# Third filter of the second layer taken from the split ring item, resident tiles moved earlier in hops 1 and 2, and loads split per tile for the first two chunks

A Trainium2 kernel in raw Bass, reviewed for correctness before it was run.

## The reference

~~~python
import numpy as np
import jax
import jax.numpy as jnp
def _softmax(x, axis=-1):
    return jax.nn.softmax(x, axis=axis)
def _gelu(x):
    return jax.nn.gelu(x, approximate=True)
def _silu(x):
    return jax.nn.silu(x)
def _sigmoid(x):
    return jax.nn.sigmoid(x)
def _layernorm(x, axis=-1, eps=1e-05):
    m = jnp.mean(x, axis=axis, keepdims=True)
    v = jnp.var(x, axis=axis, keepdims=True)
    return (x - m) / jnp.sqrt(v + eps)
def _scatter_add(tgt, idx, src, axis=0):
    return tgt.at[idx].add(src)
def _segment_sum(src, seg, n):
    return jax.ops.segment_sum(src, seg, n)
kernel_name = 'mk_adj_resnorm_d2_adj_r2_2b12ed'
def setup_inputs(seed: int=0):
    np.random.seed(seed)
    _w = jnp.asarray
    def _rec_inputs():
        import jax
        import jax.numpy as jnp
        _gk = jax.random.key(seed)
        x = -0.000929 + 1 * jax.random.normal(jax.random.fold_in(_gk, 1), (2048, 128), jnp.float32)
        _w = (1.0 + jnp.arange(2048, dtype=jnp.float32)) ** (-0.5)
        _w = _w / _w.mean()
        _pij = jnp.clip(0.000976562 * _w[:, None] * _w[None, :], 0.0, 1.0)
        _a = jax.random.uniform(jax.random.fold_in(_gk, 2), (2048, 2048)) < _pij
        _a = jnp.logical_or(_a, jnp.eye(2048, dtype=bool))
        _af = _a.astype(jnp.float32)
        _af = _af * jax.random.uniform(jax.random.fold_in(_gk, 3), (2048, 2048), jnp.float32, 0.05, 1)
        adj = _af
        return (x, adj)
    x, adj = _rec_inputs()
    def _L0_gnn_setup():
        import jax, jax.numpy as jnp
        import numpy as np
        N = 4096
        D = 128
        key = jax.random.key(seed)
        kx, ka, kw1, kw2 = jax.random.split(key, 4)
        x = jax.random.normal(kx, (N, D), dtype=jnp.float32)
        A = jax.random.uniform(ka, (N, N), dtype=jnp.float32)
        s = 0.05
        W1 = jax.random.normal(kw1, (D, D), dtype=jnp.float32) * s
        b1 = jnp.zeros((D,), dtype=jnp.float32)
        W2 = jax.random.normal(kw2, (D, D), dtype=jnp.float32) * s
        b2 = jnp.zeros((D,), dtype=jnp.float32)
        return {'x': x, 'A': A, 'W1': W1, 'b1': b1, 'W2': W2, 'b2': b2}
    _L0_gnn_all = _L0_gnn_setup()
    _L0_gnn_in = {k: v for k, v in _L0_gnn_all.items() if k in ('W1', 'b1', 'W2', 'b2')}
    del _L0_gnn_all
    def _L1_gnn_setup():
        import jax, jax.numpy as jnp
        import numpy as np
        N = 4096
        F_IN = 128
        FILTERS = 128
        EDGE_PROB = 0.004
        key = jax.random.key(seed)
        k_x, k_a, k_w1, k_w2, k_w3 = jax.random.split(key, 5)
        x = jax.random.normal(k_x, (N, F_IN), dtype=jnp.float32)
        A = (jax.random.uniform(k_a, (N, N)) < EDGE_PROB).astype(jnp.float32)
        scale = 1.0 / np.sqrt(F_IN)
        W1 = jax.random.normal(k_w1, (F_IN, FILTERS), dtype=jnp.float32) * scale
        W2 = jax.random.normal(k_w2, (F_IN, FILTERS), dtype=jnp.float32) * scale
        W3 = jax.random.normal(k_w3, (F_IN, FILTERS), dtype=jnp.float32) * scale
        return {'x': x, 'A': A, 'W1': W1, 'W2': W2, 'W3': W3}
    _L1_gnn_all = _L1_gnn_setup()
    _L1_gnn_in = {k: v for k, v in _L1_gnn_all.items() if k in ('W1', 'W2', 'W3')}
    del _L1_gnn_all
    return {'x': x, 'adj': adj, 'L0_gnn_W1': _L0_gnn_in['W1'], 'L0_gnn_b1': _L0_gnn_in['b1'], 'L0_gnn_W2': _L0_gnn_in['W2'], 'L0_gnn_b2': _L0_gnn_in['b2'], 'L1_gnn_W1': _L1_gnn_in['W1'], 'L1_gnn_W2': _L1_gnn_in['W2'], 'L1_gnn_W3': _L1_gnn_in['W3']}
def reference(x, adj, L0_gnn_W1, L0_gnn_b1, L0_gnn_W2, L0_gnn_b2, L1_gnn_W1, L1_gnn_W2, L1_gnn_W3):
    import jax
    import jax.numpy as jnp
    def _L0_gnn_ref(x, A, W1, b1, W2, b2):
        import jax, jax.numpy as jnp
        import numpy as np
        N = 4096
        D = 128
        h = jax.nn.relu(jnp.matmul(A, jnp.matmul(x, W1)) + b1)
        h = jax.nn.relu(jnp.matmul(A, jnp.matmul(h, W2)) + b2)
        return h
    def _L1_gnn_ref(x, A, W1, W2, W3):
        import jax, jax.numpy as jnp
        import numpy as np
        N = 4096
        F_IN = 128
        FILTERS = 128
        EDGE_PROB = 0.004
        A2 = A @ A
        A3 = A2 @ A
        f1 = A @ x @ W1
        f2 = A2 @ x @ W2
        f3 = A3 @ x @ W3
        return (f1 + f2 + f3) / 3.0
    x = _layernorm(x + _L0_gnn_ref(x, adj, L0_gnn_W1, L0_gnn_b1, L0_gnn_W2, L0_gnn_b2), axis=-1)
    x = _layernorm(x + _L1_gnn_ref(x, adj, L1_gnn_W1, L1_gnn_W2, L1_gnn_W3), axis=-1)
    return x
_drawn_inputs = setup_inputs
def setup_inputs(seed=0):
    import zlib
    import numpy as np
    out = dict(_drawn_inputs(seed))
    spreads = {'L0_gnn_b1': (0.0, 0.1), 'L0_gnn_b2': (0.0, 0.1)}
    factors = {}
    for name, (base, spread) in spreads.items():
        noise = np.random.default_rng([zlib.crc32(name.encode()), seed]).standard_normal(out[name].shape)
        drawn = base * np.exp(spread * noise) if base else spread * noise
        out[name] = jnp.asarray(drawn.astype(out[name].dtype))
    for name, factor in factors.items():
        out[name] = (out[name] * factor).astype(out[name].dtype)
    return out
~~~

## The kernel before

This version passed the check below.

~~~python
from contextlib import ExitStack
import concourse.bass as bass
from concourse import mybir
P = 128
N = 2048
D = 128
TILES = N // P
CHUNK = 512
CHUNKS = N // CHUNK
TPC = CHUNK // P
GROUPS = 4
STREAMED = TILES // GROUPS - 1
BLOCKS = GROUPS * STREAMED
RING = 4
HOPS = 5
NORMED = (1, 4)
HALVES = 2
EPS = 1e-5
WIDE = TILES
LIFTS = {0: 0, 2: 1, 3: 2}
X_GROUPS = ((0, 1), (1, 4), (4, 8), (8, 12), (12, 16))
WARM = 9
FIRST = 3
IN_FLIGHT = 16
F32 = mybir.dt.float32
F32R = mybir.dt.float32r
ALU = mybir.AluOpType
ACT = mybir.ActivationFunctionType
W2, B1, B2 = 0, D, D + 1
V3 = B2 + 1
PARAMS = V3 + D
TURNS = {0: ((0, 4), (1, 4)) * 4,
         1: ((0, 12), (1, 4), (0, 4), (1, 12)),
         2: ((0, 8), (1, 8), (0, 4), (1, 4), (0, 4), (1, 4))}
WIDE_AFTER = {(0, 1): 8, (2, 0): 9, (2, 1): 11}
def tile_order(hop):
    order, done = [], [0] * CHUNKS
    for c, count in TURNS.get(hop, ((0, TILES), (1, TILES))) + ((2, TILES), (3, TILES)):
        order += [(hop, c, done[c] + t) for t in range(count)]
        done[c] += count
    return order
def all_steps():
    order = [step for hop in range(HOPS) for step in tile_order(hop)]
    after = {order.index((hop, c, TILES - 1)) + WIDE_AFTER.get((hop, c), 5): (hop, c, WIDE)
             for hop in LIFTS for c in range(CHUNKS)}
    steps = []
    for at, step in enumerate(order):
        steps.append(step)
        if at in after:
            steps.append(after[at])
    return steps
STEPS = all_steps()
def streamed(k):
    return k % (STREAMED + 1) != STREAMED
def end_of(hop, c):
    return STEPS.index((hop, c, TILES - 1)) + 1
def post_step(hop, c):
    if hop == 0:
        return STEPS.index((hop, c, WIDE)) + 4
    return end_of(hop, c) + (8 if (hop, c) == (2, 1) else 4)
BEFORE = [0]
for _, _, _k in STEPS:
    BEFORE.append(BEFORE[-1] + streamed(_k))
ITEMS = BEFORE[-1]
CLOSE = {"stats": (1, 3), "moments": (2, 4), "apply": (4, 5, 7, 8), "high": 9, "low": 10}
WIDELY = {"stats": (2, 6), "moments": (4, 8), "apply": (7, 8, 10, 11), "high": 12, "low": 14}
OVERHANG = 12
LIFT_PARTS = {(0, 2, 0): 1, (1, 2, 0): 2}
def item_of(hop, c):
    return BEFORE[STEPS.index((hop, c, WIDE))]
def evacuations(n):
    return [(hop, c) for hop in range(HOPS) for c in range(CHUNKS) if (hop, c) != (HOPS - 1, CHUNKS - 1)
            and (item_of(hop, c) + 1 if hop == 0 else BEFORE[end_of(hop, c)]) + RING == n]
def norm_plan(hop, c):
    return CLOSE if hop == HOPS - 1 or c == CHUNKS - 1 else WIDELY
def norms(n, part, at=None):
    return [(hop, c) for later in range(OVERHANG + RING) for hop, c in posts(n, later) if hop in NORMED
            and later == (norm_plan(hop, c)[part] if at is None else norm_plan(hop, c)[part][at])]
def posts(n, later):
    return [(hop, c) for hop in range(HOPS) for c in range(CHUNKS)
            if (hop, c) != (HOPS - 1, CHUNKS - 1) and BEFORE[post_step(hop, c)] + RING + later == n]
def graph_layers(nc: bass.Bass, a_t, x_rows, params, lifts, out_rows):
    with ExitStack() as ctx:
        place = [1152]
        def sb(name, shape, dt=F32):
            at = place[0]
            size = 4
            for n in shape[1:]:
                size *= n
            place[0] += (size + 31) // 32 * 32
            return nc.alloc_sbuf_tensor_at(name, shape, dt, offset=at)
        def psum(name, shape, dt=F32):
            return ctx.enter_context(nc.psum_tensor(name, shape, dt))
        def sem(name):
            return ctx.enter_context(nc.semaphore(name))
        adj = sb("adj", [P, CHUNKS, BLOCKS, CHUNK])
        resident_high = sb("resident_high", [P, CHUNKS, GROUPS, CHUNK], F32R)
        resident_raw = nc.alloc_sbuf_tensor_at("resident_raw", [P, CHUNKS, GROUPS, CHUNK], F32, offset=place[0])
        resident_low = sb("resident_low", [P, CHUNKS, GROUPS, CHUNK], F32R)
        ring_high = sb("ring_high", [P, RING, CHUNK], F32R)
        ring_low = sb("ring_low", [P, RING, CHUNK], F32R)
        operand_high = sb("operand_high", [P, 2, TILES, D], F32R)
        operand_low = sb("operand_low", [P, 2, TILES, D], F32R)
        nodes = sb("nodes", [P, TILES, D])
        chunk_t = sb("chunk_t", [P, CHUNK])
        par = sb("par", [P, PARAMS])
        lift_high = sb("lift_high", [P, len(LIFTS), D], F32R)
        lift_raw = nc.alloc_sbuf_tensor_at("lift_raw", [P, len(LIFTS), D], F32, offset=place[0])
        lift_low = sb("lift_low", [P, len(LIFTS), D], F32R)
        ident = sb("ident", [P, P])
        stats = sb("stats", [P, TPC, 6])
        moments = sb("moments", [P, TPC, 2])
        variance = sb("variance", [P, TPC])
        neg_mean = sb("neg_mean", [P, TPC])
        exponent = sb("exponent", [P, TPC])
        rstd = sb("rstd", [P, TPC])
        shift = sb("shift", [P, TPC])
        filters = psum("filters", [P, CHUNKS, CHUNK])
        pair = psum("pair", [P, 2, CHUNK])
        turned = psum("turned", [P, TPC, D])
        weighted = psum("weighted", [P, TPC, D])
        adj_in = [[sem(f"adj_in{c}_{n}") for n in range(BLOCKS)] for c in range(CHUNKS)]
        resident_in = [[sem(f"resident_in{c}_{j}") for j in range(GROUPS)] for c in range(CHUNKS)]
        x_in = [sem(f"x_in{g}") for g in range(len(X_GROUPS))]
        layer_0_in = sem("layer_0_in")
        lifts_in = sem("lifts_in")
        layer_1_in = sem("layer_1_in")
        warm_ready = sem("warm_ready")
        ident_zero = sem("ident_zero")
        ident_ready = sem("ident_ready")
        high_ready = sem("high_ready")
        low_ready = sem("low_ready")
        high_used = sem("high_used")
        low_used = sem("low_used")
        resident_high_ready = sem("resident_high_ready")
        resident_low_ready = sem("resident_low_ready")
        lift_high_ready = sem("lift_high_ready")
        lift_low_ready = sem("lift_low_ready")
        chunk_summed = sem("chunk_summed")
        chunk_evacuated = sem("chunk_evacuated")
        post_multiplied = sem("post_multiplied")
        operand_high_ready = sem("operand_high_ready")
        operand_low_ready = sem("operand_low_ready")
        residual_added = sem("residual_added")
        stats_ready = sem("stats_ready")
        moments_ready = sem("moments_ready")
        mean_ready = sem("mean_ready")
        variance_ready = sem("variance_ready")
        exponent_ready = sem("exponent_ready")
        rstd_ready = sem("rstd_ready")
        shift_ready = sem("shift_ready")
        normalised = sem("normalised")
        last_normalised = sem("last_normalised")
        out_stored = sem("out_stored")
        block = ctx.enter_context(nc.Block())
        half_tiles = TPC // HALVES
        last_hop_groups = [slice(c * TPC, (c + 1) * TPC) for c in range(CHUNKS - 1)]
        last_hop_groups += [slice(t, t + half_tiles) for t in range(TILES - TPC, TILES, half_tiles)]
        last_banks = [weighted, turned]
        halves = [slice(h * half_tiles, (h + 1) * half_tiles) for h in range(HALVES)]
        whole_groups = len(NORMED) * CHUNKS - 1
        def sums_of(hop, c):
            if hop in (0, 1, 4):
                return filters[:, c, :]
            if hop == 2:
                return filters[:, 3, :] if c == 2 else pair[:, c % 3, :]
            return pair[:, (c + 1) % 2, :]
        def operands(hop, c):
            return len(X_GROUPS) + hop * CHUNKS + c + 1
        def residuals(hop, c):
            return NORMED.index(hop) * CHUNKS + c + 1
        def half_of(hop, c, half):
            return (residuals(hop, c) - 1) * HALVES + half
        def alone(c, k):
            return c < 2 and k < 2 * TPC
        def arrival(c, k):
            j, i = k // (STREAMED + 1), k % (STREAMED + 1)
            if i == STREAMED:
                return resident_in[c][j]
            return adj_in[c][j * STREAMED + (i if alone(c, k) else 0)]
        def residents(c, k):
            order = tile_order(0)
            return sum(not streamed(tile) for _, _, tile in order[:order.index((0, c, k)) + 1])
        def sets(hop):
            return 1 if hop == 0 else 2
        def lift_set(n):
            return slice(0, 1) if n == 1 else slice(1, len(LIFTS))
        @block.sync
        def _(sp):
            def load(c, k):
                j, i = k // (STREAMED + 1), k % (STREAMED + 1)
                if i == STREAMED:
                    sp.dma_start(resident_raw[:, c, j, :], a_t[c, :, k, :]).then_inc(arrival(c, k), 16)
                elif alone(c, k):
                    sp.dma_start(adj[:, c, j * STREAMED + i, :], a_t[c, :, k, :]).then_inc(arrival(c, k), 16)
                elif i == 0:
                    group = slice(j * STREAMED, (j + 1) * STREAMED)
                    sp.dma_start(adj[:, c, group, :], a_t[c, :, k:k + STREAMED, :]).then_inc(arrival(c, k), 16)
            def load_x(g):
                part = slice(*X_GROUPS[g])
                sp.dma_start(nodes[:, part, :], x_rows[:, part, :]).then_inc(x_in[g], 16)
            load_x(0)
            load_x(1)
            tiles = [(c, k) for hop, c, k in tile_order(0)]
            for n, (c, k) in enumerate(tiles):
                if n < FIRST:
                    continue
                for g, (first, _) in enumerate(X_GROUPS):
                    if g > 1 and (c, k) == (0, first):
                        load_x(g)
                if n >= IN_FLIGHT:
                    sp.wait_ge(arrival(*tiles[n - IN_FLIGHT]), 16)
                load(c, k)
                if n == 24:
                    sp.dma_start(lift_raw[:, lift_set(1), :], lifts[:, lift_set(1), :]).then_inc(lifts_in, 16)
                    sp.dma_start(par[:, W2:V3], params[:, W2:V3]).then_inc(layer_0_in, 16)
            sp.dma_start(lift_raw[:, lift_set(2), :], lifts[:, lift_set(2), :]).then_inc(lifts_in, 16)
            sp.dma_start(par[:, V3:], params[:, V3:]).then_inc(layer_1_in, 16)
            for n, tiles in enumerate(last_hop_groups):
                if n < CHUNKS - 1:
                    sp.wait_ge(normalised, (CHUNKS + n + 1) * TPC)
                else:
                    sp.wait_ge(last_normalised, n - CHUNKS + 2)
                sp.dma_start(out_rows[:, tiles, :], nodes[:, tiles, :]).then_inc(out_stored, 16)
            sp.wait_ge(out_stored, 16 * len(last_hop_groups))
        @block.gpsimd
        def _(pool):
            nc.gpsimd.memset(ident[:], 0.0).then_inc(ident_zero, 1)
            pool.wait_ge(ident_zero, 1)
            nc.gpsimd.affine_select(out=ident[:], in_=ident[:], compare_op=ALU.not_equal, fill=1.0, base=0,
                                    pattern=[[-1, P]], channel_multiplier=1).then_inc(ident_ready, 1)
            nc.gpsimd.memset(exponent[:], -0.5).then_inc(exponent_ready, 1)
            pool.wait_ge(exponent_ready, 1)
            for m in range((whole_groups + 1) * HALVES):
                n, half = m // HALVES, m % HALVES
                part = halves[half]
                if n:
                    pool.wait_ge(normalised, (n - 1) * TPC + (half + 1) * half_tiles)
                pool.wait_ge(variance_ready, m + 1)
                nc.gpsimd.tensor_tensor(rstd[:, part], variance[:, part], exponent[:, part], ALU.pow
                                        ).then_inc(rstd_ready, 1)
                if n < whole_groups:
                    pool.wait_ge(rstd_ready, m + 1)
                    pool.wait_ge(mean_ready, m + 1)
                    nc.gpsimd.tensor_tensor(shift[:, part], neg_mean[:, part], rstd[:, part], ALU.mult
                                            ).then_inc(shift_ready, 1)
        @block.tensor
        def _(pe):
            def bank_free(hop, c):
                if hop in (0, 2, 3) and c > 0:
                    pe.wait_ge(operand_low_ready, operands(hop, c - 1))
                elif hop in NORMED and c > 0:
                    pe.wait_ge(residual_added, residuals(hop, c - 1))
                elif hop == 2:
                    pe.wait_ge(residual_added, CHUNKS)
            def post(hop, c):
                pe.wait_ge(chunk_evacuated, hop * CHUNKS + c + 1)
                if (hop, c) == (1, 0):
                    pe.wait_ge(ident_ready, 1)
                elif (hop, c) == (3, 0):
                    pe.wait_ge(layer_1_in, 16)
                elif (hop, c) == (0, 0):
                    pe.wait_ge(layer_0_in, 16)
                bank_free(hop, c)
                for t in range(TPC):
                    tile = chunk_t[:, t * P:(t + 1) * P]
                    if hop in (0, 3):
                        w = V3 if hop else W2
                        last = nc.tensor.matmul(weighted[:, t, :], tile, par[:, w:w + D], start=True, stop=True)
                    else:
                        last = nc.tensor.transpose(turned[:, t, :], tile, ident[:])
                last.then_inc(post_multiplied, 1)
            def tile_products(hop, c, k, n):
                j, i = k // (STREAMED + 1), k % (STREAMED + 1)
                if k == WIDE:
                    bank = filters[:, c, :] if hop else pair[:, c % 2, :]
                    y_high, y_low = lift_high[:, LIFTS[hop], :], lift_low[:, LIFTS[hop], :]
                    first, last = hop < 3, hop == 0
                    if c == 0 and hop < 3:
                        pe.wait_ge(lift_low_ready, sets(hop))
                else:
                    bank = sums_of(hop, c)
                    y_high, y_low = operand_high[:, hop % 2, k, :], operand_low[:, hop % 2, k, :]
                    first, last = k == 0 and hop != 4, k == TILES - 1
                if i < STREAMED:
                    a_high, a_low = ring_high[:, n % RING, :], ring_low[:, n % RING, :]
                    pe.wait_ge(high_ready, n + 1)
                else:
                    a_high, a_low = resident_high[:, c, j, :], resident_low[:, c, j, :]
                    if hop == 0:
                        pe.wait_ge(resident_high_ready, residents(c, k))
                nc.tensor.matmul(bank, y_low, a_high, start=first, stop=False)
                used = nc.tensor.matmul(bank, y_high, a_high, start=False, stop=False)
                if i < STREAMED:
                    used.then_inc(high_used, 1)
                    pe.wait_ge(low_ready, n + 1)
                elif hop == 0:
                    pe.wait_ge(resident_low_ready, residents(c, k))
                used = nc.tensor.matmul(bank, y_high, a_low, start=False, stop=last)
                if i < STREAMED:
                    used.then_inc(low_used, 1)
                if k == TILES - 1:
                    used.then_inc(chunk_summed, 1)
            def warm():
                nc.tensor.matmul(turned[:, 0, :], chunk_t[:, 0:P], chunk_t[:, 0:P], start=True, stop=True)
            pe.wait_ge(warm_ready, 1)
            for _ in range(WARM):
                warm()
            n = 0
            for at, (hop, c, k) in enumerate(STEPS):
                for h in range(HOPS):
                    for chunk in range(CHUNKS):
                        if (h, chunk) != (HOPS - 1, CHUNKS - 1) and post_step(h, chunk) == at:
                            post(h, chunk)
                if hop == 0 and c == 0:
                    for g, (first, _) in enumerate(X_GROUPS):
                        if first == k:
                            pe.wait_ge(operand_low_ready, g + 1)
                elif c == 0 and k % TPC == 0 and k != WIDE:
                    pe.wait_ge(operand_low_ready, operands(hop - 1, k // TPC))
                tile_products(hop, c, k, n)
                n += streamed(k)
                if at < FIRST:
                    warm()
            pe.wait_ge(residual_added, residuals(HOPS - 1, CHUNKS - 2))
            for half in range(HALVES):
                bank = last_banks[half]
                tiles = last_hop_groups[CHUNKS - 1 + half]
                nc.tensor.matmul(bank[:, 0:half_tiles, :], ident[:], nodes[:, tiles, :], start=True, stop=False)
                pe.wait_ge(chunk_evacuated, HOPS * CHUNKS + half)
                for t in range(half_tiles):
                    k = half * half_tiles + t
                    last = nc.tensor.matmul(bank[:, t, :], chunk_t[:, k * P:(k + 1) * P], ident[:],
                                            start=False, stop=(t == half_tiles - 1))
                last.then_inc(post_multiplied, 1)
        @block.scalar
        def _(act):
            def evacuate(hop, c):
                if hop == 0:
                    act.wait_ge(low_used, item_of(hop, c) + 1)
                else:
                    act.wait_ge(chunk_summed, hop * CHUNKS + c + 1)
                if hop or c:
                    act.wait_ge(post_multiplied, hop * CHUNKS + c)
                if hop < 2:
                    if (hop, c) == (0, 0):
                        act.wait_ge(layer_0_in, 16)
                    b = B2 if hop else B1
                    source = sums_of(hop, c) if hop else pair[:, c % 2, :]
                    nc.scalar.activation(chunk_t[:], source, ACT.Relu, bias=par[:, b:b + 1]).then_inc(chunk_evacuated, 1)
                elif hop < 4:
                    nc.scalar.activation(chunk_t[:], sums_of(hop, c), ACT.Copy).then_inc(chunk_evacuated, 1)
                else:
                    nc.scalar.activation(chunk_t[:], sums_of(hop, c), ACT.Copy, scale=1.0 / 3.0
                                         ).then_inc(chunk_evacuated, 1)
            def operand_tiles(hop, c):
                part = slice(c * TPC, (c + 1) * TPC)
                if hop == 1:
                    act.wait_ge(normalised, (c + 1) * TPC)
                    source = nodes[:, part, :]
                else:
                    act.wait_ge(post_multiplied, hop * CHUNKS + c + 1)
                    source = turned[:] if hop == 2 else weighted[:]
                nc.scalar.activation(operand_high[:, (hop + 1) % 2, part, :], source, ACT.Copy
                                     ).then_inc(operand_high_ready, 1)
            def x_tiles(g):
                part = slice(*X_GROUPS[g])
                act.wait_ge(x_in[g], 16)
                nc.scalar.activation(operand_high[:, 0, part, :], nodes[:, part, :], ACT.Copy
                                     ).then_inc(operand_high_ready, 1)
            def lift_part(n):
                act.wait_ge(lifts_in, 16 * n)
                nc.scalar.activation(lift_high[:, lift_set(n), :], lift_raw[:, lift_set(n), :], ACT.Copy
                                     ).then_inc(lift_high_ready, 1)
            def norm_apply(hop, c, t):
                tile = nodes[:, c * TPC + t, :]
                if t % half_tiles == 0:
                    act.wait_ge(shift_ready, half_of(hop, c, t // half_tiles) + 1)
                nc.scalar.activation(tile, tile, ACT.Identity, bias=shift[:, t:t + 1], scale=rstd[:, t:t + 1]
                                     ).then_inc(normalised, 1)
            def visits(n):
                for hop, c in evacuations(n):
                    evacuate(hop, c)
                for hop, c in posts(n, 0):
                    if hop in (0, 2, 3):
                        operand_tiles(hop, c)
                for t in range(TPC):
                    for hop, c in norms(n, "apply", t):
                        norm_apply(hop, c, t)
                for hop, c in norms(n, "high"):
                    if hop == 1:
                        operand_tiles(hop, c)
            for k in range(FIRST):
                act.dma_start(adj[:, 0, k, :], a_t[0, :, k, :]).then_inc(adj_in[0][k], 16)
            n = 0
            for hop, c, k in STEPS:
                j, i = k // (STREAMED + 1), k % (STREAMED + 1)
                if hop == 0 and c == 0:
                    for g, (first, _) in enumerate(X_GROUPS):
                        if first == k:
                            x_tiles(g)
                if (hop, c, k) in LIFT_PARTS:
                    lift_part(LIFT_PARTS[hop, c, k])
                if i < STREAMED:
                    visits(n)
                    if n >= RING:
                        act.wait_ge(high_used, n - RING + 1)
                        act.wait_ge(low_ready, n - RING + 1)
                    if k == WIDE:
                        act.wait_ge(chunk_summed, hop * CHUNKS + c + 1)
                        source = sums_of(hop, c)
                    else:
                        if hop == 0:
                            act.wait_ge(arrival(c, k), 16)
                        source = adj[:, c, j * STREAMED + i, :]
                    nc.scalar.activation(ring_high[:, n % RING, :], source, ACT.Copy).then_inc(high_ready, 1)
                    n += 1
                elif hop == 0:
                    act.wait_ge(arrival(c, k), 16)
                    nc.scalar.activation(resident_high[:, c, j, :], resident_raw[:, c, j, :], ACT.Copy
                                         ).then_inc(resident_high_ready, 1)
            for n in range(ITEMS, ITEMS + OVERHANG):
                visits(n)
            act.wait_ge(chunk_summed, HOPS * CHUNKS)
            act.wait_ge(post_multiplied, HOPS * CHUNKS - 1)
            for half in range(HALVES):
                part = slice(half * half_tiles * P, (half + 1) * half_tiles * P)
                nc.scalar.activation(chunk_t[:, part], filters[:, CHUNKS - 1, part], ACT.Copy, scale=1.0 / 3.0
                                     ).then_inc(chunk_evacuated, 1)
        @block.vector
        def _(dve):
            def residual(hop, c):
                group = nodes[:, c * TPC:(c + 1) * TPC, :]
                dve.wait_ge(post_multiplied, hop * CHUNKS + c + 1)
                if (hop, c) == (4, 0):
                    dve.wait_ge(normalised, CHUNKS * TPC)
                nc.vector.tensor_tensor(group, turned[:], group, ALU.add).then_inc(residual_added, 1)
            def norm_stats(hop, c, half, rows):
                for t in range(half_tiles):
                    last = nc.vector.bn_stats(stats[:, half * half_tiles + t, :], rows[:, t, :])
                last.then_inc(stats_ready, 1)
            def norm_moments(hop, c, half):
                m = half_of(hop, c, half)
                part = halves[half]
                dve.wait_ge(stats_ready, m + 1)
                for t in range(half_tiles):
                    t += half * half_tiles
                    last = nc.vector.bn_aggr(moments[:, t, :], stats[:, t, :])
                last.then_inc(moments_ready, 1)
                dve.wait_ge(moments_ready, m + 1)
                if m >= HALVES:
                    dve.wait_ge(shift_ready, m - HALVES + 1)
                nc.vector.tensor_scalar(variance[:, part], moments[:, part, 1], EPS, None, ALU.add
                                        ).then_inc(variance_ready, 1)
            def norm_mean(half):
                part = halves[half]
                nc.vector.tensor_scalar(neg_mean[:, part], moments[:, part, 0], -1.0, None, ALU.mult
                                        ).then_inc(mean_ready, 1)
            def operand_tiles(hop, c):
                part = slice(c * TPC, (c + 1) * TPC)
                dve.wait_ge(operand_high_ready, operands(hop, c))
                high, low = operand_high[:, (hop + 1) % 2, part, :], operand_low[:, (hop + 1) % 2, part, :]
                source = {1: nodes[:, part, :], 2: turned[:]}.get(hop, weighted[:])
                nc.vector.tensor_tensor(low, source, high.bitcast(F32), ALU.subtract).then_inc(operand_low_ready, 1)
            def x_tiles(g):
                part = slice(*X_GROUPS[g])
                dve.wait_ge(operand_high_ready, g + 1)
                nc.vector.tensor_tensor(operand_low[:, 0, part, :], nodes[:, part, :],
                                        operand_high[:, 0, part, :].bitcast(F32), ALU.subtract
                                        ).then_inc(operand_low_ready, 1)
            def lift_part(n):
                dve.wait_ge(lift_high_ready, n)
                nc.vector.tensor_tensor(lift_low[:, lift_set(n), :], lift_raw[:, lift_set(n), :],
                                        lift_high[:, lift_set(n), :].bitcast(F32), ALU.subtract
                                        ).then_inc(lift_low_ready, 1)
            def visits(n):
                for hop, c in posts(n, 0):
                    if hop in NORMED:
                        residual(hop, c)
                for hop, c in posts(n, 1):
                    if hop in (0, 2, 3):
                        operand_tiles(hop, c)
                for half in range(HALVES):
                    for hop, c in norms(n, "stats", half):
                        first = c * TPC + half * half_tiles
                        dve.wait_ge(residual_added, residuals(hop, c))
                        norm_stats(hop, c, half, nodes[:, first:first + half_tiles, :])
                    for hop, c in norms(n, "moments", half):
                        norm_moments(hop, c, half)
                        norm_mean(half)
                for hop, c in norms(n, "low"):
                    if hop == 1:
                        operand_tiles(hop, c)
            nc.vector.memset(chunk_t[:, 0:P], 0.0).then_inc(warm_ready, 1)
            n = 0
            for hop, c, k in STEPS:
                j, i = k // (STREAMED + 1), k % (STREAMED + 1)
                if hop == 0 and c == 0:
                    for g, (first, _) in enumerate(X_GROUPS):
                        if first == k:
                            x_tiles(g)
                if (hop, c, k) in LIFT_PARTS:
                    lift_part(LIFT_PARTS[hop, c, k])
                if i < STREAMED:
                    visits(n)
                    if n >= RING:
                        dve.wait_ge(low_used, n - RING + 1)
                    dve.wait_ge(high_ready, n + 1)
                    source = sums_of(hop, c) if k == WIDE else adj[:, c, j * STREAMED + i, :]
                    nc.vector.tensor_tensor(ring_low[:, n % RING, :], source, ring_high[:, n % RING, :].bitcast(F32),
                                            ALU.subtract).then_inc(low_ready, 1)
                    n += 1
                elif hop == 0:
                    dve.wait_ge(resident_high_ready, residents(c, k))
                    nc.vector.tensor_tensor(resident_low[:, c, j, :], resident_raw[:, c, j, :],
                                            resident_high[:, c, j, :].bitcast(F32), ALU.subtract
                                            ).then_inc(resident_low_ready, 1)
            for n in range(ITEMS, ITEMS + OVERHANG):
                visits(n)
            hop, c = HOPS - 1, CHUNKS - 1
            for half in range(HALVES):
                dve.wait_ge(post_multiplied, HOPS * CHUNKS + half)
                norm_stats(hop, c, half, last_banks[half])
                norm_moments(hop, c, half)
            for half in range(HALVES):
                first = c * TPC + half * half_tiles
                dve.wait_ge(rstd_ready, half_of(hop, c, half) + 1)
                for t in range(half_tiles):
                    at = half * half_tiles + t
                    last = nc.vector.tensor_scalar(nodes[:, first + t, :], last_banks[half][:, t, :],
                                                   moments[:, at, 0:1], rstd[:, at:at + 1], ALU.subtract, ALU.mult)
                last.then_inc(last_normalised, 1)
def kernel(x, adj, L0_gnn_W1, L0_gnn_b1, L0_gnn_W2, L0_gnn_b2, L1_gnn_W1, L1_gnn_W2, L1_gnn_W3):
    import numpy as np
    import concourse.bacc as bacc
    from concourse.bass_utils import run_bass_kernel_spmd
    x, adj = np.asarray(x), np.asarray(adj)
    arrays = {
        "a_t": adj.reshape(CHUNKS, CHUNK, TILES, P).transpose(0, 3, 2, 1),
        "x_rows": x.reshape(TILES, P, D).transpose(1, 0, 2),
        "params": np.concatenate([np.asarray(L0_gnn_W2), np.asarray(L0_gnn_b1)[:, None],
                                  np.asarray(L0_gnn_b2)[:, None], np.asarray(L1_gnn_W3)], axis=1),
        "lifts": np.stack([np.asarray(L0_gnn_W1), np.asarray(L1_gnn_W1), np.asarray(L1_gnn_W2)], axis=1),
    }
    arrays = {name: np.ascontiguousarray(a) for name, a in arrays.items()}
    nc = bacc.Bacc("TRN2", target_bir_lowering=False, num_devices=1, dynamic_dma_scratch_size=1024)
    ins = [nc.dram_tensor(name, a.shape, F32, kind="ExternalInput").ap() for name, a in arrays.items()]
    out_rows = nc.dram_tensor("out_rows", (P, TILES, D), F32, kind="ExternalOutput").ap()
    graph_layers(nc, *ins, out_rows)
    r = run_bass_kernel_spmd(nc, [arrays], core_ids=[0])
    return np.asarray(r.results[0]["out_rows"]).transpose(1, 0, 2).reshape(N, D)
~~~

## The change

In hop 3 the product with `L1_gnn_W3` no longer goes through an evacuated `chunk_t` and an fp32 matmul. `third_filter` multiplies the high and low parts already in the ring for the wide item by a split W3, which is loaded late into lift slot 0 once hop 0 is done with it. Hops 1 and 2 visit resident tiles first in some turns, so that TensorE has work while the ring refills. Chunks 0 and 1 load every adjacency tile by its own DMA, so hop 0 can start on each as it lands.

~~~diff
--- before.py
+++ after.py
@@ -17,8 +17,9 @@
 HALVES = 2
 EPS = 1e-5
 WIDE = TILES
 LIFTS = {0: 0, 2: 1, 3: 2}
+LAST_LIFT = 0
 X_GROUPS = ((0, 1), (1, 4), (4, 8), (8, 12), (12, 16))
 WARM = 9
 FIRST = 3
 IN_FLIGHT = 16
@@ -26,20 +27,24 @@
 F32R = mybir.dt.float32r
 ALU = mybir.AluOpType
 ACT = mybir.ActivationFunctionType
 W2, B1, B2 = 0, D, D + 1
-V3 = B2 + 1
-PARAMS = V3 + D
-TURNS = {0: ((0, 4), (1, 4)) * 4,
-         1: ((0, 12), (1, 4), (0, 4), (1, 12)),
-         2: ((0, 8), (1, 8), (0, 4), (1, 4), (0, 4), (1, 4))}
+PARAMS = B2 + 1
+def streamed(k):
+    return k % (STREAMED + 1) != STREAMED
+def resident_first(tiles):
+    return sorted(tiles, key=lambda k: streamed(k) or k == TILES - 1)
+ALL = range(TILES)
+TURNS = {0: [(c, range(g, g + TPC)) for g in range(0, TILES, TPC) for c in (0, 1)] + [(2, ALL), (3, ALL)],
+         1: [(0, range(0, 12)), (1, range(0, 4)), (0, range(12, 16)), (1, resident_first(range(4, 16))),
+             (2, resident_first(ALL)), (3, resident_first(ALL))],
+         2: [(0, resident_first(range(0, 8))), (1, resident_first(range(0, 8))), (0, range(8, 12)), (1, range(8, 12)),
+             (0, range(12, 16)), (1, range(12, 16)), (2, ALL), (3, ALL)]}
 WIDE_AFTER = {(0, 1): 8, (2, 0): 9, (2, 1): 11}
 def tile_order(hop):
-    order, done = [], [0] * CHUNKS
-    for c, count in TURNS.get(hop, ((0, TILES), (1, TILES))) + ((2, TILES), (3, TILES)):
-        order += [(hop, c, done[c] + t) for t in range(count)]
-        done[c] += count
-    return order
+    return [(hop, c, k) for c, tiles in TURNS.get(hop, [(c, ALL) for c in range(CHUNKS)]) for k in tiles]
+def first_of(hop, c):
+    return next(k for _, chunk, k in tile_order(hop) if chunk == c)
 def all_steps():
     order = [step for hop in range(HOPS) for step in tile_order(hop)]
     after = {order.index((hop, c, TILES - 1)) + WIDE_AFTER.get((hop, c), 5): (hop, c, WIDE)
              for hop in LIFTS for c in range(CHUNKS)}
@@ -49,24 +54,22 @@
         if at in after:
             steps.append(after[at])
     return steps
 STEPS = all_steps()
-def streamed(k):
-    return k % (STREAMED + 1) != STREAMED
 def end_of(hop, c):
     return STEPS.index((hop, c, TILES - 1)) + 1
 def post_step(hop, c):
-    if hop == 0:
-        return STEPS.index((hop, c, WIDE)) + 4
+    if hop in (0, 3):
+        return STEPS.index((hop, c, WIDE)) + (4 if hop == 0 else 1)
     return end_of(hop, c) + (8 if (hop, c) == (2, 1) else 4)
 BEFORE = [0]
 for _, _, _k in STEPS:
     BEFORE.append(BEFORE[-1] + streamed(_k))
 ITEMS = BEFORE[-1]
 CLOSE = {"stats": (1, 3), "moments": (2, 4), "apply": (4, 5, 7, 8), "high": 9, "low": 10}
 WIDELY = {"stats": (2, 6), "moments": (4, 8), "apply": (7, 8, 10, 11), "high": 12, "low": 14}
 OVERHANG = 12
-LIFT_PARTS = {(0, 2, 0): 1, (1, 2, 0): 2}
+LIFT_PARTS = {(0, 2, 0): 1, (1, 2, 0): 2, (2, 2, 0): 3}
 def item_of(hop, c):
     return BEFORE[STEPS.index((hop, c, WIDE))]
 def evacuations(n):
     return [(hop, c) for hop in range(HOPS) for c in range(CHUNKS) if (hop, c) != (HOPS - 1, CHUNKS - 1)
@@ -122,10 +125,9 @@
         adj_in = [[sem(f"adj_in{c}_{n}") for n in range(BLOCKS)] for c in range(CHUNKS)]
         resident_in = [[sem(f"resident_in{c}_{j}") for j in range(GROUPS)] for c in range(CHUNKS)]
         x_in = [sem(f"x_in{g}") for g in range(len(X_GROUPS))]
         layer_0_in = sem("layer_0_in")
-        lifts_in = sem("lifts_in")
-        layer_1_in = sem("layer_1_in")
+        lifts_in = [sem(f"lifts_in{n}") for n in range(3)]
         warm_ready = sem("warm_ready")
         ident_zero = sem("ident_zero")
         ident_ready = sem("ident_ready")
         high_ready = sem("high_ready")
@@ -171,9 +173,9 @@
             return NORMED.index(hop) * CHUNKS + c + 1
         def half_of(hop, c, half):
             return (residuals(hop, c) - 1) * HALVES + half
         def alone(c, k):
-            return c < 2 and k < 2 * TPC
+            return c < 2
         def arrival(c, k):
             j, i = k // (STREAMED + 1), k % (STREAMED + 1)
             if i == STREAMED:
                 return resident_in[c][j]
@@ -181,11 +183,11 @@
         def residents(c, k):
             order = tile_order(0)
             return sum(not streamed(tile) for _, _, tile in order[:order.index((0, c, k)) + 1])
         def sets(hop):
-            return 1 if hop == 0 else 2
+            return {0: 1, 2: 2, 3: 3}[hop]
         def lift_set(n):
-            return slice(0, 1) if n == 1 else slice(1, len(LIFTS))
+            return slice(1, len(LIFTS)) if n == 2 else slice(0, 1)
         @block.sync
         def _(sp):
             def load(c, k):
                 j, i = k // (STREAMED + 1), k % (STREAMED + 1)
@@ -211,12 +213,13 @@
                 if n >= IN_FLIGHT:
                     sp.wait_ge(arrival(*tiles[n - IN_FLIGHT]), 16)
                 load(c, k)
                 if n == 24:
-                    sp.dma_start(lift_raw[:, lift_set(1), :], lifts[:, lift_set(1), :]).then_inc(lifts_in, 16)
-                    sp.dma_start(par[:, W2:V3], params[:, W2:V3]).then_inc(layer_0_in, 16)
-            sp.dma_start(lift_raw[:, lift_set(2), :], lifts[:, lift_set(2), :]).then_inc(lifts_in, 16)
-            sp.dma_start(par[:, V3:], params[:, V3:]).then_inc(layer_1_in, 16)
+                    sp.dma_start(lift_raw[:, lift_set(1), :], lifts[:, lift_set(1), :]).then_inc(lifts_in[0], 16)
+                    sp.dma_start(par[:], params[:]).then_inc(layer_0_in, 16)
+            sp.dma_start(lift_raw[:, lift_set(2), :], lifts[:, lift_set(2), :]).then_inc(lifts_in[1], 16)
+            sp.wait_ge(post_multiplied, CHUNKS)
+            sp.dma_start(lift_raw[:, lift_set(3), :], lifts[:, len(LIFTS):, :]).then_inc(lifts_in[2], 16)
             for n, tiles in enumerate(last_hop_groups):
                 if n < CHUNKS - 1:
                     sp.wait_ge(normalised, (CHUNKS + n + 1) * TPC)
                 else:
@@ -253,43 +256,53 @@
                     pe.wait_ge(residual_added, residuals(hop, c - 1))
                 elif hop == 2:
                     pe.wait_ge(residual_added, CHUNKS)
             def post(hop, c):
-                pe.wait_ge(chunk_evacuated, hop * CHUNKS + c + 1)
+                pe.wait_ge(chunk_evacuated, (hop - (hop > 3)) * CHUNKS + c + 1)
                 if (hop, c) == (1, 0):
                     pe.wait_ge(ident_ready, 1)
-                elif (hop, c) == (3, 0):
-                    pe.wait_ge(layer_1_in, 16)
                 elif (hop, c) == (0, 0):
                     pe.wait_ge(layer_0_in, 16)
                 bank_free(hop, c)
                 for t in range(TPC):
                     tile = chunk_t[:, t * P:(t + 1) * P]
-                    if hop in (0, 3):
-                        w = V3 if hop else W2
-                        last = nc.tensor.matmul(weighted[:, t, :], tile, par[:, w:w + D], start=True, stop=True)
+                    if hop == 0:
+                        last = nc.tensor.matmul(weighted[:, t, :], tile, par[:, W2:W2 + D], start=True, stop=True)
                     else:
                         last = nc.tensor.transpose(turned[:, t, :], tile, ident[:])
+                last.then_inc(post_multiplied, 1)
+            def third_filter(c, n):
+                bank_free(3, c)
+                pe.wait_ge(low_ready, n + 1)
+                w_high, w_low = lift_high[:, LAST_LIFT, :], lift_low[:, LAST_LIFT, :]
+                for t in range(TPC):
+                    tile = slice(t * P, (t + 1) * P)
+                    z_high, z_low = ring_high[:, n % RING, tile], ring_low[:, n % RING, tile]
+                    nc.tensor.matmul(weighted[:, t, :], z_low, w_high, start=True, stop=False)
+                    nc.tensor.matmul(weighted[:, t, :], z_high, w_high, start=False, stop=False)
+                    last = nc.tensor.matmul(weighted[:, t, :], z_high, w_low, start=False, stop=True)
                 last.then_inc(post_multiplied, 1)
             def tile_products(hop, c, k, n):
                 j, i = k // (STREAMED + 1), k % (STREAMED + 1)
                 if k == WIDE:
                     bank = filters[:, c, :] if hop else pair[:, c % 2, :]
                     y_high, y_low = lift_high[:, LIFTS[hop], :], lift_low[:, LIFTS[hop], :]
                     first, last = hop < 3, hop == 0
-                    if c == 0 and hop < 3:
+                    if c == 0:
                         pe.wait_ge(lift_low_ready, sets(hop))
                 else:
                     bank = sums_of(hop, c)
                     y_high, y_low = operand_high[:, hop % 2, k, :], operand_low[:, hop % 2, k, :]
-                    first, last = k == 0 and hop != 4, k == TILES - 1
+                    first, last = k == first_of(hop, c) and hop != 4, k == TILES - 1
                 if i < STREAMED:
                     a_high, a_low = ring_high[:, n % RING, :], ring_low[:, n % RING, :]
                     pe.wait_ge(high_ready, n + 1)
                 else:
                     a_high, a_low = resident_high[:, c, j, :], resident_low[:, c, j, :]
                     if hop == 0:
                         pe.wait_ge(resident_high_ready, residents(c, k))
+                if hop == 3 and k == WIDE:
+                    third_filter(c, n)
                 nc.tensor.matmul(bank, y_low, a_high, start=first, stop=False)
                 used = nc.tensor.matmul(bank, y_high, a_high, start=False, stop=False)
                 if i < STREAMED:
                     used.then_inc(high_used, 1)
@@ -306,18 +319,20 @@
             pe.wait_ge(warm_ready, 1)
             for _ in range(WARM):
                 warm()
             n = 0
+            known = [0] * HOPS
             for at, (hop, c, k) in enumerate(STEPS):
                 for h in range(HOPS):
                     for chunk in range(CHUNKS):
-                        if (h, chunk) != (HOPS - 1, CHUNKS - 1) and post_step(h, chunk) == at:
+                        if h != 3 and (h, chunk) != (HOPS - 1, CHUNKS - 1) and post_step(h, chunk) == at:
                             post(h, chunk)
-                if hop == 0 and c == 0:
+                if hop == 0 and c == 0 and k != WIDE:
                     for g, (first, _) in enumerate(X_GROUPS):
                         if first == k:
                             pe.wait_ge(operand_low_ready, g + 1)
-                elif c == 0 and k % TPC == 0 and k != WIDE:
+                elif k != WIDE and k // TPC >= known[hop]:
+                    known[hop] = k // TPC + 1
                     pe.wait_ge(operand_low_ready, operands(hop - 1, k // TPC))
                 tile_products(hop, c, k, n)
                 n += streamed(k)
                 if at < FIRST:
@@ -326,9 +341,9 @@
             for half in range(HALVES):
                 bank = last_banks[half]
                 tiles = last_hop_groups[CHUNKS - 1 + half]
                 nc.tensor.matmul(bank[:, 0:half_tiles, :], ident[:], nodes[:, tiles, :], start=True, stop=False)
-                pe.wait_ge(chunk_evacuated, HOPS * CHUNKS + half)
+                pe.wait_ge(chunk_evacuated, (HOPS - 1) * CHUNKS + half)
                 for t in range(half_tiles):
                     k = half * half_tiles + t
                     last = nc.tensor.matmul(bank[:, t, :], chunk_t[:, k * P:(k + 1) * P], ident[:],
                                             start=False, stop=(t == half_tiles - 1))
@@ -368,9 +383,9 @@
                 act.wait_ge(x_in[g], 16)
                 nc.scalar.activation(operand_high[:, 0, part, :], nodes[:, part, :], ACT.Copy
                                      ).then_inc(operand_high_ready, 1)
             def lift_part(n):
-                act.wait_ge(lifts_in, 16 * n)
+                act.wait_ge(lifts_in[n - 1], 16)
                 nc.scalar.activation(lift_high[:, lift_set(n), :], lift_raw[:, lift_set(n), :], ACT.Copy
                                      ).then_inc(lift_high_ready, 1)
             def norm_apply(hop, c, t):
                 tile = nodes[:, c * TPC + t, :]
@@ -379,9 +394,10 @@
                 nc.scalar.activation(tile, tile, ACT.Identity, bias=shift[:, t:t + 1], scale=rstd[:, t:t + 1]
                                      ).then_inc(normalised, 1)
             def visits(n):
                 for hop, c in evacuations(n):
-                    evacuate(hop, c)
+                    if hop != 3:
+                        evacuate(hop, c)
                 for hop, c in posts(n, 0):
                     if hop in (0, 2, 3):
                         operand_tiles(hop, c)
                 for t in range(TPC):
@@ -538,10 +554,11 @@
     arrays = {
         "a_t": adj.reshape(CHUNKS, CHUNK, TILES, P).transpose(0, 3, 2, 1),
         "x_rows": x.reshape(TILES, P, D).transpose(1, 0, 2),
         "params": np.concatenate([np.asarray(L0_gnn_W2), np.asarray(L0_gnn_b1)[:, None],
-                                  np.asarray(L0_gnn_b2)[:, None], np.asarray(L1_gnn_W3)], axis=1),
-        "lifts": np.stack([np.asarray(L0_gnn_W1), np.asarray(L1_gnn_W1), np.asarray(L1_gnn_W2)], axis=1),
+                                  np.asarray(L0_gnn_b2)[:, None]], axis=1),
+        "lifts": np.stack([np.asarray(L0_gnn_W1), np.asarray(L1_gnn_W1), np.asarray(L1_gnn_W2),
+                            np.asarray(L1_gnn_W3)], axis=1),
     }
     arrays = {name: np.ascontiguousarray(a) for name, a in arrays.items()}
     nc = bacc.Bacc("TRN2", target_bir_lowering=False, num_devices=1, dynamic_dma_scratch_size=1024)
     ins = [nc.dram_tensor(name, a.shape, F32, kind="ExternalInput").ap() for name, a in arrays.items()]
~~~

## The check

The check is the build for the chip, then a run in the instruction-level simulator with its race detector on. The run must end, and the outputs must be finite and agree with the reference within bounds. The ways it can end:

A. it passes
B. a data race: two accesses to the same memory (SBUF, PSUM or DRAM) that nothing orders, a PSUM bank conflict among them
C. a semaphore race: a wait that different increments can meet, or an increment or clear that is not ordered with a wait and can change what the wait sees
D. deadlock or hang: instructions wait on each other for ever, whether the build finds the cycle, the simulator stops, or the run times out
E. NaN or inf turns up in an output or on the way
F. wrong values: finite, but they differ from the reference by more than the check allows
G. a read of memory that was never written or still holds another tile's data, or an access out of bounds
H. the build refuses the kernel: no space, an operand or instruction that the hardware rules do not allow, or a check of the builder such as low-precision accumulation
I. the chip stops the program with an error

## The review, before the run

**Lift slot 0 reuse (highest risk).** `lift_raw` and `lift_low` share bytes, so the third lift DMA overwrites the low part of W1. Its guard is `sp.wait_ge(post_multiplied, CHUNKS)`. Count 4 is `post(0, 3)`, four steps after `(0, 3, WIDE)`, the last reader of slot 0 in TensorE order. The earlier ScalarE and VectorE accesses reach TensorE through `lift_low_ready`. ScalarE rewrites `lift_high` slot 0 after `lifts_in[2]`, VectorE follows `lift_high_ready` 3, and TensorE waits for `sets(3)` = 3 before `third_filter`. The source `lifts[:, len(LIFTS):, :]` has shape [128, 1, 128], as does the target. Safe.

**Ring slot in `third_filter`.** It runs after the `high_ready` wait and waits for `low_ready` n+1 itself. `high_used` and `low_used` for that item fire on later matmuls, so neither half can be refilled early.

**`weighted` bank.** For c > 0, `bank_free(3, c)` waits until VectorE has read the previous chunk. For c = 0 the last readers were the hop 0 operand splits, which hop 1 already waited for. The four `t` groups open and close one after another, so a `start=True` clearing the bank's bits harms nothing.

**`pair` banks.** Removing the hop 3 evacuation leaves the wide item's two reads. TensorE waits for its `low_ready` during chunk c+1, before chunk c+2 reuses the bank.

**Counts.**
- `chunk_evacuated` is 12 after hops 0–2. `post(4, 0)` waits for 13, and the last halves wait for 16 and 17 after 15 plus 1 and 2.
- `post_multiplied` still gains 4 in hop 3. `evacuate(4, 0)` waits for 16, ScalarE's tail for 19, VectorE's for 20 and 21.

**Reordered tiles.** `resident_first` keeps tile 15 last, so `end_of`, `chunk_summed` and `last` hold. `start` now follows `first_of`, for example k = 3 in hop 1 chunk 2. Resident tiles were all waited for in hop 0.

**Deadlock over the ring (worked out).** With B items consumed, ScalarE and VectorE can reach `visits(B + 4)`.
- Hop 1 posts sit at B = 69, 77, 89, 102. Their evacuations are at 71, 80, 92, 104, all within reach.
- Post bases are 73, 81, 93, 106. The low operands of hop 1 come at 87, 95, 107, 116.
- Hop 2 needs groups 0 and 1 at B = 100 (k = 3, then 7), group 2 at 112 and group 3 at 118. The limits are 104, 116 and 122, so all are met.
- Hop 3 operands come at high/low visits 173/174, 186/187, 199/200, 212/213. Hop 4 needs the last at B = 213, limit 217.

**Norm interleaving.** Spacing between the first two chunks falls to 8 items. Stats run at 75, 79, 83, 87 and moments at 77, 81, 85, 89. Applies end at 84 before the next begin at 88. Every `m` count stays in order. The residual of (1, 1) at 81 precedes the half-1 moments of (1, 0), but it needs only the evacuation at 80, so there is no cycle.

**The `known` branch in hop 0.** Chunk 1 now falls into the `elif` with `operands(-1, g)` = 2 + g. Chunk 0 has already waited for those values, so it is harmless.

**Loads.** With `alone` true for c < 2, each streamed tile has its own `adj_in` entry. `load` and `arrival` agree, including ScalarE's first three.

**Build and shapes.** No use of `V3` or `layer_1_in` remains. `par` is 130 columns on both sides, and SBUF use falls. All `third_filter` operands are F32R, written by ScalarE or VectorE, with 128 output columns inside one bank.

**Numerics.** Three split products replace one fp32 product, the same scheme as the other lifts. Orientation is right: the ring holds features by nodes, so `z.T @ W3` gives node rows.

Least trust: the slot 0 overwrite through the alias, then the early wait on group 1 in hop 2. Both are closed by the lines above.

A 88%, B 4%, C 1%, D 3%, E 0.5%, F 1.5%, G 0.5%, H 1.3%, I 0.2%.

Forecast: A.

## The result

The version passed the check.

## An earlier try

An earlier version of this change failed with a semaphore race:

~~~text
SemaphoreRace: Activation (I-2358) waits for semaphore $170 lifts_in >= 32, which can be met by SP (I-174) (incremented it to 32) and also by SP (I-176) (incremented it to 48): on hardware the wait may pass after either.
~~~

From that version to this one:

~~~diff
--- before.py
+++ after.py
@@ -126,7 +126,7 @@
         resident_in = [[sem(f"resident_in{c}_{j}") for j in range(GROUPS)] for c in range(CHUNKS)]
         x_in = [sem(f"x_in{g}") for g in range(len(X_GROUPS))]
         layer_0_in = sem("layer_0_in")
-        lifts_in = sem("lifts_in")
+        lifts_in = [sem(f"lifts_in{n}") for n in range(3)]
         warm_ready = sem("warm_ready")
         ident_zero = sem("ident_zero")
         ident_ready = sem("ident_ready")
@@ -214,11 +214,11 @@
                     sp.wait_ge(arrival(*tiles[n - IN_FLIGHT]), 16)
                 load(c, k)
                 if n == 24:
-                    sp.dma_start(lift_raw[:, lift_set(1), :], lifts[:, lift_set(1), :]).then_inc(lifts_in, 16)
+                    sp.dma_start(lift_raw[:, lift_set(1), :], lifts[:, lift_set(1), :]).then_inc(lifts_in[0], 16)
                     sp.dma_start(par[:], params[:]).then_inc(layer_0_in, 16)
-            sp.dma_start(lift_raw[:, lift_set(2), :], lifts[:, lift_set(2), :]).then_inc(lifts_in, 16)
+            sp.dma_start(lift_raw[:, lift_set(2), :], lifts[:, lift_set(2), :]).then_inc(lifts_in[1], 16)
             sp.wait_ge(post_multiplied, CHUNKS)
-            sp.dma_start(lift_raw[:, lift_set(3), :], lifts[:, len(LIFTS):, :]).then_inc(lifts_in, 16)
+            sp.dma_start(lift_raw[:, lift_set(3), :], lifts[:, len(LIFTS):, :]).then_inc(lifts_in[2], 16)
             for n, tiles in enumerate(last_hop_groups):
                 if n < CHUNKS - 1:
                     sp.wait_ge(normalised, (CHUNKS + n + 1) * TPC)
@@ -384,7 +384,7 @@
                 nc.scalar.activation(operand_high[:, 0, part, :], nodes[:, part, :], ACT.Copy
                                      ).then_inc(operand_high_ready, 1)
             def lift_part(n):
-                act.wait_ge(lifts_in, 16 * n)
+                act.wait_ge(lifts_in[n - 1], 16)
                 nc.scalar.activation(lift_high[:, lift_set(n), :], lift_raw[:, lift_set(n), :], ACT.Copy
                                      ).then_inc(lift_high_ready, 1)
             def norm_apply(hop, c, t):
~~~

## Which parts matter

Each of these was run through the same check:

- the change without its part at lines 330 to 543 (from `pe.wait_ge(chunk_evacuated, HOPS * CHUNKS + half)`) of the kernel before: was refused by the build ("AssertionError: in_.size() = 33024, out.size() = 16640 in_.shape = (128, 258), out.shape = (128, 130) /   line 564, in kernel: graph_layers(nc, *ins, out_rows) /   line 190, in graph_layers: @block.sync")

## Why

**The lift semaphores.** Apart from the left-out part below, this is the only place where a run shows a slip failing. The earlier try counted three lift DMAs on one `lifts_in` and waited for `16 * n`. The detector reported that the wait for 32 could be met by the second DMA and also by the third.

Code order shows why.
- SP issues the third DMA after `sp.wait_ge(post_multiplied, CHUNKS)`. Count 4 comes from `post(0, 3)`, which TensorE runs with 58 ring items consumed.
- ScalarE reaches `lift_part(2)` at step (1, 2, 0), after filling item 75. Filling that item needs `high_used` at 72.
- So the third DMA's gate is always open before ScalarE waits for the second, and nothing holds the third back until that wait has passed.

The Trainium skill's page "DMA: Bandwidth & Descriptors" says that DMAs in flight on one semaphore can fill each other's count before the first has landed. Now each DMA has its own semaphore, and `act.wait_ge(lifts_in[n - 1], 16)` can be met by one DMA only. The diff between the two versions contains nothing else.

**Lift slot 0.** `lift_raw` and `lift_low` share bytes, so the third DMA lands on the low part of the first-layer W1. `post(0, 3)` stands four steps after (0, 3, WIDE), the last TensorE read of slot 0 in hop 0, so count 4 covers that read. The earlier ScalarE and VectorE accesses reach TensorE through `lift_low_ready`. The new contents reach `third_filter` through `sets(3)` = 3. A lower count in SP's wait would let the DMA overwrite W1 while hop 0 still needed it (not run).

**Start of a sum.** `resident_first` makes k = 3 the first tile of some chunks, and the start flag follows through `k == first_of(hop, c)`. With the old `k == 0`, tile 0 would begin a new sum in the bank and drop the resident products already there (not run).

**Ring and PSUM.** `third_filter` reads both ring halves before the matmuls that raise `high_used` and `low_used` for that item. In `weighted` the four column groups run one after another. The Trainium skill's page "PSUM — Partial Sum Buffer" says a starting matmul clears the bank's written bits and leaves the data, so finished groups survive. `bank_free(3, c)` holds chunk c until VectorE has split chunk c-1.

**Counts.** Hop 3 no longer evacuates, so `chunk_evacuated` stands at 12 when hop 4 begins. `post(4, 0)` waits for 13 and the last halves for 16 and 17. With the old `hop * CHUNKS`, hop 4 would wait for 17 at its first post. ScalarE gets there only in its tail, after `chunk_summed` has reached 20, which TensorE would never reach: a deadlock (not run).

**The part left out.** Without the last hunks the build stops: the source has 258 columns and `par` has 130. This shows that the host-side `params` must shrink together with `PARAMS`. The build stopped before anything else in that part could be tested.

**Not settled.** The kernel before also put two lift DMAs on one `lifts_in`, with waits for 16 and 32, and passed. Why the detector did not report it is not shown. No timing is shown, so any gain from the new order is unknown.

## On a chip

A simulator pass does not show that the split products in `float32r` round on a chip as they do in the simulator; nothing shown settles this. The separate lift semaphores suit a chip as well, because the DMA skill page describes partial increments of DMAs in flight mixing on a shared semaphore. Whether the reordering saves time was not run.

## The review in hindsight

The forecast was right. What decided it was working the waits out in numbers: the slot 0 guard at `post_multiplied` 4, the `chunk_evacuated` values 13, 16 and 17, and the ring limits 104, 116 and 122. These agree with the code when counted again.

There is one real gap. The review named "the slot 0 overwrite through the alias" as the place of least trust and followed who writes the bytes and who reads them. Its semaphore counts cover `chunk_evacuated` and `post_multiplied`, and it cites `lifts_in[2]` only in passing. It never asks why the three DMAs need three semaphores, though that is exactly where the earlier try failed.

The question could be answered from the code. The wait in `lift_part(2)` comes after SP's gate for the third DMA is already open, so a shared count would be ambiguous and the separate semaphores remove that. With that step written down, the 1% for C would have rested on an argument.

## What to carry to other kernels

When a change adds a DMA to a semaphore that already counts others, ask for each wait whether a later DMA can be issued before the wait has passed. If it can while an earlier one may still be in flight, give each DMA its own semaphore; the earlier try failed on this alone. When a packed parameter array that a DMA moves whole shrinks, change the host array and the on-chip tile together, because the build compares their sizes at the DMA.
